# Scan phase of the vision-Mamba kernel: deferred and split carry of the previous y sum in PSUM, add_y schedule at unit-pair boundaries, earlier take_y, split doubling DMAs

A Trainium2 kernel in raw Bass, reviewed for correctness before it was run.

## The reference

~~~python
import numpy as np
import jax
import jax.numpy as jnp
def _softmax(x, axis=-1):
    return jax.nn.softmax(x, axis=axis)
def _gelu(x):
    return jax.nn.gelu(x, approximate=True)
def _silu(x):
    return jax.nn.silu(x)
def _sigmoid(x):
    return jax.nn.sigmoid(x)
def _layernorm(x, axis=-1, eps=1e-05):
    m = jnp.mean(x, axis=axis, keepdims=True)
    v = jnp.var(x, axis=axis, keepdims=True)
    return (x - m) / jnp.sqrt(v + eps)
def _scatter_add(tgt, idx, src, axis=0):
    return tgt.at[idx].add(src)
def _segment_sum(src, seg, n):
    return jax.ops.segment_sum(src, seg, n)
kernel_name = 'mk_conv_preact_d2_conv_nhwc768_r2_3e757d'
def setup_inputs(seed: int=0):
    np.random.seed(seed)
    _w = jnp.asarray
    def _rec_inputs():
        import jax
        import jax.numpy as jnp
        _gk = jax.random.key(seed)
        x = -0.0004039 + 1 * jax.random.normal(jax.random.fold_in(_gk, 1), (4, 32, 32, 384), jnp.float32)
        return x
    x = _rec_inputs()
    def _L0_conv_setup():
        import jax, jax.numpy as jnp
        import numpy as np
        B_, H_, W_, DM = (4, 32, 32, 384)
        DI = int(0.5 * DM)
        N = 16
        R = -(-DM // 16)
        K = 4
        def selective_scan(xs, dts, As, Bs, Cs, Dsk):
            u = jnp.moveaxis(xs, -1, 0)
            d = jnp.moveaxis(dts, -1, 0)
            Bt = jnp.moveaxis(Bs, -1, 0)
            Ct = jnp.moveaxis(Cs, -1, 0)
            def step(h, inp):
                u_t, d_t, B_t, C_t = inp
                dA = jnp.exp(d_t[..., None] * As)
                h = h * dA + (d_t * u_t)[..., None] * B_t[:, :, None, :]
                y = jnp.einsum('bkcn,bkn->bkc', h, C_t)
                return (h, y)
            h0 = jnp.zeros(u.shape[1:] + (As.shape[-1],), u.dtype)
            _, ys = jax.lax.scan(step, h0, (u, d, Bt, Ct))
            ys = jnp.moveaxis(ys, 0, -1)
            return ys + Dsk[None, :, :, None] * xs
        key = jax.random.key(seed)
        ks = jax.random.split(key, 8)
        s = lambda i, shape, sc=0.02: jax.random.normal(ks[i], shape, jnp.float32) * sc
        return dict(x=jax.random.normal(ks[0], (B_, H_, W_, DM), jnp.float32), in_proj_w=s(1, (2 * DI, DM)), conv_w=s(2, (DI, 1, 3, 3)), conv_b=jnp.zeros((DI,), jnp.float32), x_proj_w=s(3, (K, R + 2 * N, DI)), dt_projs_w=s(4, (K, DI, R)), dt_projs_b=s(5, (K, DI)), A_logs=jnp.log(jnp.tile(jnp.arange(1, N + 1, dtype=jnp.float32)[None, :], (K * DI, 1))), Ds=jnp.ones((K * DI,), jnp.float32), out_norm_g=jnp.ones((DI,), jnp.float32), out_norm_b=jnp.zeros((DI,), jnp.float32), out_proj_w=s(6, (DM, DI)))
    _L0_conv_all = _L0_conv_setup()
    _L0_conv_in = {k: v for k, v in _L0_conv_all.items() if k in ('in_proj_w', 'conv_w', 'conv_b', 'x_proj_w', 'dt_projs_w', 'dt_projs_b', 'A_logs', 'Ds', 'out_norm_g', 'out_norm_b', 'out_proj_w')}
    del _L0_conv_all
    def _L1_conv_setup():
        import jax, jax.numpy as jnp
        import numpy as np
        B, H, W, C = (32, 32, 32, 384)
        E = 4
        TOPK = 2
        HD = int(C * 0.25)
        key = jax.random.key(seed)
        ks = jax.random.split(key, 7)
        x = jax.random.normal(ks[0], (B, H, W, C), dtype=jnp.float32)
        router_w = jax.random.normal(ks[1], (E, C), dtype=jnp.float32) * 0.02
        router_b = jnp.zeros((E,), dtype=jnp.float32)
        fc1_w = jax.random.normal(ks[2], (E, HD, C), dtype=jnp.float32) * (1.0 / np.sqrt(C))
        fc1_b = jax.random.normal(ks[3], (E, HD), dtype=jnp.float32) * 0.01
        fc2_w = jax.random.normal(ks[4], (E, C, HD), dtype=jnp.float32) * (1.0 / np.sqrt(HD))
        fc2_b = jax.random.normal(ks[5], (E, C), dtype=jnp.float32) * 0.01
        return {'x': x, 'router_w': router_w, 'router_b': router_b, 'fc1_w': fc1_w, 'fc1_b': fc1_b, 'fc2_w': fc2_w, 'fc2_b': fc2_b}
    _L1_conv_all = _L1_conv_setup()
    _L1_conv_in = {k: v for k, v in _L1_conv_all.items() if k in ('router_w', 'router_b', 'fc1_w', 'fc1_b', 'fc2_w', 'fc2_b')}
    del _L1_conv_all
    return {'x': x, 'L0_conv_in_proj_w': _L0_conv_in['in_proj_w'], 'L0_conv_conv_w': _L0_conv_in['conv_w'], 'L0_conv_conv_b': _L0_conv_in['conv_b'], 'L0_conv_x_proj_w': _L0_conv_in['x_proj_w'], 'L0_conv_dt_projs_w': _L0_conv_in['dt_projs_w'], 'L0_conv_dt_projs_b': _L0_conv_in['dt_projs_b'], 'L0_conv_A_logs': _L0_conv_in['A_logs'], 'L0_conv_Ds': _L0_conv_in['Ds'], 'L0_conv_out_norm_g': _L0_conv_in['out_norm_g'], 'L0_conv_out_norm_b': _L0_conv_in['out_norm_b'], 'L0_conv_out_proj_w': _L0_conv_in['out_proj_w'], 'L1_conv_router_w': _L1_conv_in['router_w'], 'L1_conv_router_b': _L1_conv_in['router_b'], 'L1_conv_fc1_w': _L1_conv_in['fc1_w'], 'L1_conv_fc1_b': _L1_conv_in['fc1_b'], 'L1_conv_fc2_w': _L1_conv_in['fc2_w'], 'L1_conv_fc2_b': _L1_conv_in['fc2_b']}
def reference(x, L0_conv_in_proj_w, L0_conv_conv_w, L0_conv_conv_b, L0_conv_x_proj_w, L0_conv_dt_projs_w, L0_conv_dt_projs_b, L0_conv_A_logs, L0_conv_Ds, L0_conv_out_norm_g, L0_conv_out_norm_b, L0_conv_out_proj_w, L1_conv_router_w, L1_conv_router_b, L1_conv_fc1_w, L1_conv_fc1_b, L1_conv_fc2_w, L1_conv_fc2_b):
    import jax
    import jax.numpy as jnp
    def _L0_conv_ref(x, in_proj_w, conv_w, conv_b, x_proj_w, dt_projs_w, dt_projs_b, A_logs, Ds, out_norm_g, out_norm_b, out_proj_w):
        import jax, jax.numpy as jnp
        import numpy as np
        B_, H_, W_, DM = (4, 32, 32, 384)
        DI = int(0.5 * DM)
        N = 16
        R = -(-DM // 16)
        K = 4
        def selective_scan(xs, dts, As, Bs, Cs, Dsk):
            u = jnp.moveaxis(xs, -1, 0)
            d = jnp.moveaxis(dts, -1, 0)
            Bt = jnp.moveaxis(Bs, -1, 0)
            Ct = jnp.moveaxis(Cs, -1, 0)
            def step(h, inp):
                u_t, d_t, B_t, C_t = inp
                dA = jnp.exp(d_t[..., None] * As)
                h = h * dA + (d_t * u_t)[..., None] * B_t[:, :, None, :]
                y = jnp.einsum('bkcn,bkn->bkc', h, C_t)
                return (h, y)
            h0 = jnp.zeros(u.shape[1:] + (As.shape[-1],), u.dtype)
            _, ys = jax.lax.scan(step, h0, (u, d, Bt, Ct))
            ys = jnp.moveaxis(ys, 0, -1)
            return ys + Dsk[None, :, :, None] * xs
        B, H, W, _ = x.shape
        L = H * W
        xz = x @ in_proj_w.T
        xh, z = jnp.split(xz, 2, axis=-1)
        xc = jnp.transpose(xh, (0, 3, 1, 2))
        xc = jax.lax.conv_general_dilated(xc, conv_w, (1, 1), 'SAME', feature_group_count=DI)
        xc = jax.nn.silu(xc + conv_b[None, :, None, None])
        x_flat = xc.reshape(B, DI, L)
        x_t = jnp.transpose(xc, (0, 1, 3, 2)).reshape(B, DI, L)
        x_hwwh = jnp.stack([x_flat, x_t], 1)
        xs = jnp.concatenate([x_hwwh, jnp.flip(x_hwwh, -1)], 1)
        x_dbl = jnp.einsum('bkdl,kcd->bkcl', xs, x_proj_w)
        dts, Bs, Cs = jnp.split(x_dbl, [R, R + N], axis=2)
        dts = jnp.einsum('bkrl,kdr->bkdl', dts, dt_projs_w)
        dts = jax.nn.softplus(dts + dt_projs_b[None, :, :, None])
        As = -jnp.exp(A_logs).reshape(K, DI, N)
        out_y = selective_scan(xs, dts, As, Bs, Cs, Ds.reshape(K, DI))
        inv_y = jnp.flip(out_y[:, 2:4], -1)
        wh_y = jnp.transpose(out_y[:, 1].reshape(B, DI, W, H), (0, 1, 3, 2)).reshape(B, DI, L)
        invwh_y = jnp.transpose(inv_y[:, 1].reshape(B, DI, W, H), (0, 1, 3, 2)).reshape(B, DI, L)
        y = out_y[:, 0] + inv_y[:, 0] + wh_y + invwh_y
        y = jnp.transpose(y, (0, 2, 1)).reshape(B, H, W, DI)
        mu = y.mean(-1, keepdims=True)
        var = y.var(-1, keepdims=True)
        y = (y - mu) / jnp.sqrt(var + 1e-05) * out_norm_g + out_norm_b
        y = y * jax.nn.silu(z)
        return y @ out_proj_w.T
    def _L1_conv_ref(x, router_w, router_b, fc1_w, fc1_b, fc2_w, fc2_b):
        import jax, jax.numpy as jnp
        import numpy as np
        B, H, W, C = (32, 32, 32, 384)
        E = 4
        TOPK = 2
        HD = int(C * 0.25)
        b, h, w, c = x.shape
        xt = x.reshape(b, h * w, c)
        logits = jnp.einsum('bsc,ec->bse', xt, router_w) + router_b
        probs = jax.nn.softmax(logits, axis=-1)
        topk_w, topk_idx = jax.lax.top_k(probs, TOPK)
        topk_w = topk_w / (jnp.sum(topk_w, axis=-1, keepdims=True) + 1e-08)
        combine = jnp.sum(jax.nn.one_hot(topk_idx, E, dtype=xt.dtype) * topk_w[..., None], axis=-2)
        hmid = jax.nn.gelu(jnp.einsum('bsc,ehc->bseh', xt, fc1_w) + fc1_b, approximate=False)
        hw = hmid * combine[..., None]
        out = jnp.einsum('bseh,ech->bsc', hw, fc2_w)
        out = out + jnp.einsum('bse,ec->bsc', combine, fc2_b)
        return out.reshape(b, h, w, c)
    def _gn(v, G=32, eps=1e-05):
        B_, H_, W_, C_ = v.shape
        g = v.reshape(B_, H_, W_, G, C_ // G)
        m = jnp.mean(g, axis=(1, 2, 4), keepdims=True)
        s = jnp.var(g, axis=(1, 2, 4), keepdims=True)
        return ((g - m) / jnp.sqrt(s + eps)).reshape(v.shape)
    def _ln_c(v, eps=1e-06):
        m = jnp.mean(v, axis=-1, keepdims=True)
        s = jnp.var(v, axis=-1, keepdims=True)
        return (v - m) / jnp.sqrt(s + eps)
    def _ln_t(v, eps=1e-05):
        m = jnp.mean(v, axis=-1, keepdims=True)
        s = jnp.var(v, axis=-1, keepdims=True)
        return (v - m) / jnp.sqrt(s + eps)
    def _to_tokens(v):
        B_, H_, W_, C_ = v.shape
        return v.reshape(B_, H_ * W_, C_)
    def _from_tokens(t, like):
        return t.reshape(like.shape)
    x = x + _L0_conv_ref(_gn(x), L0_conv_in_proj_w, L0_conv_conv_w, L0_conv_conv_b, L0_conv_x_proj_w, L0_conv_dt_projs_w, L0_conv_dt_projs_b, L0_conv_A_logs, L0_conv_Ds, L0_conv_out_norm_g, L0_conv_out_norm_b, L0_conv_out_proj_w)
    x = x + _L1_conv_ref(_gn(x), L1_conv_router_w, L1_conv_router_b, L1_conv_fc1_w, L1_conv_fc1_b, L1_conv_fc2_w, L1_conv_fc2_b)
    return x
_drawn_inputs = setup_inputs
def setup_inputs(seed=0):
    import zlib
    import numpy as np
    out = dict(_drawn_inputs(seed))
    spreads = {'L0_conv_conv_b': (0.0, 0.1),
     'L0_conv_Ds': (1.0, 0.6),
     'L0_conv_out_norm_g': (1.0, 0.2),
     'L0_conv_out_norm_b': (0.0, 0.314),
     'L1_conv_router_b': (0.0, 0.1)}
    factors = {'L0_conv_x_proj_w': 64.0,
     'L0_conv_dt_projs_w': 64.0,
     'L0_conv_dt_projs_b': 64.0,
     'L0_conv_A_logs': 64.0,
     'L1_conv_fc1_b': 8.0,
     'L1_conv_fc2_b': 8.0}
    for name, (base, spread) in spreads.items():
        noise = np.random.default_rng([zlib.crc32(name.encode()), seed]).standard_normal(out[name].shape)
        drawn = base * np.exp(spread * noise) if base else spread * noise
        out[name] = jnp.asarray(drawn.astype(out[name].dtype))
    for name, factor in factors.items():
        out[name] = (out[name] * factor).astype(out[name].dtype)
    return out
~~~

## The kernel before

This version passed the check below.

Parts that the change does not touch are left out, as marked.

~~~python
from contextlib import ExitStack
import concourse.bass as bass
from concourse import mybir
F32 = mybir.dt.float32
BF16 = mybir.dt.bfloat16
ALU = mybir.AluOpType
ACT = mybir.ActivationFunctionType
AX_X = mybir.AxisListType.X
P = 128
BATCH = 4
HW = 32
L = HW * HW
C = 384
NC = C // P
GN_GROUPS = 32
DI = 192
HALF = DI - P
N = 16
R = 24
DIRS = 4
KIND = 3
PAIRS = BATCH // 2
TT = L // P
PAD = HW + 2
EXPERTS = 4
HID = 96
BANK = 512
PIECES = 3
PR = 32
KEPT = ("wout", "gam", "bet", "wr", "rb", "b1", "b2", "spread", "eyeb", "wdt", "apar", "dpar", "mask", "ones")
PROJ = 4
UNITS = 4 * BATCH
CG = 3
NP = N // 2
STEPS = NP * CG
BLK = 8
RING = 4
CROWS = 3
TRIPLES = 4
LAG = 7
ROUNDS = 3
AHEAD = 2
LN2 = 0.693147
LOG_MAX = 80.0
Y_STORED = 16 * 3
LAST_U = UNITS - 1
KINDS = (2, 0, 1)
XD = ((0, 2, 1, 3), (0, 1, 2, 3))
def need(eng, semaphore, value):
    if isinstance(value, int) and value <= 0:
        return
    eng.wait_ge(semaphore, value)
def neighbours(chunk):
    assert C // GN_GROUPS <= P
    return [c for c in range(NC) if abs(c - chunk) <= 1]
def halves():
    return [slice(q * BANK, (q + 1) * BANK) for q in range(L // BANK)]
def unit_of(u):
    return u // 4, u // 2 % 2, u % 2
def chunks_of(u):
    order = [("Z", ch) for ch in range(4)] + [("BT", 0)]
    if u % 2 == 0:
        order += [("UT", ch) for ch in range(4)]
    return order + [("DUP", i) for i in range(4)]
CHUNK = {}
for _u in range(UNITS):
    for _what in chunks_of(_u):
        CHUNK[(_u, *_what)] = len(CHUNK)
def chunk_slot(what, i):
    return {"Z": 0, "BT": 4, "UT": 5, "DUP": 16}[what] + i
def u_load(b, what):
    return 3 * b + ("flat", "turned", "skip").index(what)
def by_block(t):
    return t.rearrange("p (j k) -> p k j", k=BLK)
def turned_from(t):
    return t.rearrange("p (j k w) -> p k w j", k=BLK, w=HW)
def turned_to(t):
    return t.rearrange("p (k w j) -> p k w j", k=BLK, w=HW)
def load_rows(sp, d, keep, shared, u):
    b, o, s = unit_of(u)
# ... lines 81 to 83 left out
def load_u(sp, d, keep, shared, b, what):
    part = slice(b % 2 * HALF, (b % 2 + 1) * HALF)
    src = d["u"][b // 2] if what == "skip" else d["ub"][b // 2, ("flat", "turned").index(what)]
    sp.dma_start(keep["u01"][:], src[b % 2]).then_inc(shared["u_in"], 16)
    for lh in range(2):
        dst, rest = keep["u2"][lh * HALF:(lh + 1) * HALF], src[2, part]
        if what == "skip":
            sp.dma_start(dst, rest[:, halves()[lh]]).then_inc(shared["u_in"], 16)
        else:
            sp.dma_start(dst.rearrange("c (k j) -> c k j", k=BLK),
                         rest.rearrange("c (k r j) -> c k r j", k=BLK, r=2)[:, :, lh]).then_inc(shared["u_in"], 16)
def round_cols(r):
    return slice(r * BANK, (r + 1) * BANK)
def tokens(t, blk):
    return t[:, blk * P:(blk + 1) * P]
class Units:
    def __init__(self, nc, ctx, keep, ys, shared):
        def sb(name, shape, dt=F32):
            return ctx.enter_context(nc.sbuf_tensor("m_" + name, shape, dt))
        def sem(name):
            return ctx.enter_context(nc.semaphore("m_" + name))
# ... lines 105 to 108 left out
        self.lnz = flat["y1"][:, 0:ROUNDS * BANK]
        self.dup = (ys["y1"], sb("dup", [P, CG, L]))
        self.wz = flat["y1"][:, ROUNDS * BANK:]
        self.ut = sb("ut", [P, BLK, DI])
        self.dtut = sb("dtut", [P, 2, BLK, DI])
        self.bt = sb("bt", [P, 2, N, BLK])
        self.amin = sb("amin", [P, UNITS // BATCH * STEPS])
        self.aneg = sb("aneg", [P, UNITS // BATCH * STEPS])
        self.dsum = sb("dsum", [P, 2])
        self.dd = keep["area"][:].rearrange("p a l -> p (a l)").rearrange("p (n k j) -> p n k j", n=N, k=BLK)
        self.pm = ctx.enter_context(nc.psum_tensor("m_pm", [P, BANK], F32))
# ... lines 120 to 136 left out
        self.b_row = sem("b_row")
        self.dup_in = [sem(f"dup_in{g}") for g in range(CG)]
    def build_d(self, eng, tt, u, piece):
        eng.wait_ge(self.chunk_taken, CHUNK[u, "BT", 0] + 1)
        need(eng, self.b_row, STEPS * (u - 1) + 6 * (piece + 1) if u else 0)
        rows_n = slice(4 * piece, 4 * piece + 4)
        shape = [P, 4 * BLK, HALF]
        tt(self.dd[:, rows_n].rearrange("p n k j -> p (n k) j"),
           self.bt[:, u % 2, rows_n].rearrange("p n k -> p (n k)").unsqueeze(2).broadcast_to(shape),
           self.keep["mask"][:].unsqueeze(1).broadcast_to(shape), ALU.mult).then_inc(self.d_odd if piece % 2 else self.d_even, 1)
    def double(self, sp, u, groups):
        for g in groups:
            sp.wait_ge(self.chunk_taken, CHUNK[u, "DUP", 1 if g < 2 else 3] + 1)
# ... lines 150 to 152 left out
    def chunk(self, pe, u, what, i):
        b, o, s = unit_of(u)
        pm, rows, u01, u2, eye = self.pm, self.keep["rows"], self.keep["u01"], self.keep["u2"], self.keep["eye"]
        need(pe, self.chunk_taken, CHUNK[u, what, i])
        if what == "Z":
            pe.wait_ge(self.shared["rows_in"], 16 * 2 * (u + 1))
            for x in range(2):
                mm = pe.matmul(pm[:, x * DI:(x + 1) * DI], tokens(rows[0:R + 1], 2 * i + x), self.keep["wdt"][:, o + 2 * s],
                               start=True, stop=True)
        if what == "BT":
            for blk in range(BLK):
                mm = pe.transpose(pm[:, blk * N:(blk + 1) * N], tokens(rows[PR:PR + N], blk), eye[PR:PR + N, PR:PR + N])
        if what == "UT":
            pe.wait_ge(self.shared["u_in"], 16 * 3 * (u_load(b, ("flat", "turned")[o]) + 1))
            for lh in range(2):
                part = slice(lh * HALF, (lh + 1) * HALF)
                for x in range(2):
                    blk = 2 * i + x
                    pe.matmul(pm[part, x * DI + P:(x + 1) * DI], u2[part, blk * HALF:(blk + 1) * HALF], eye[part, part],
                              start=True, stop=True)
                mm = pe.transpose(pm[:, lh * DI:lh * DI + P], tokens(u01[:], 2 * i + lh), eye[:])
        if what == "DUP":
            pe.wait_ge(self.dt_ready, ROUNDS * (u + 1))
            r, chans = i % 2, slice(0, P) if i < 2 else slice(P, DI)
            here = slice(r * HALF, (r + 1) * HALF)
            for blk in range(BLK):
                mm = pe.transpose(pm[0:chans.stop - chans.start, blk::BLK], self.dt_of[here, blk, chans], eye[here, here])
        mm.then_inc(self.chunk_done, 1)
    def take_chunk(self, act, u, what, i):
# ... lines 182 to 195 left out
        if what == "DUP":
            cols = halves()[i % 2]
            if i < 2:
                nc.scalar.copy(self.dup[u % 2][HALF:P, 1, cols], pm[HALF:P])
            dst, src = self.dup[u % 2][0:HALF, 0 if i < 2 else 2, cols], pm[0:HALF]
        nc.scalar.copy(dst, src).then_inc(self.chunk_taken, 1)
    def exponent(self, act, u, part):
        nc, zs, ez = self.nc, self.zs, self.ez
        if part == 0:
            act.wait_ge(self.chunk_taken, CHUNK[u, "Z", 3] + 1)
            nc.scalar.activation(ez, zs, ACT.Abs).then_inc(self.abs_ready, 1)
        if part == 1:
            act.wait_ge(self.abs_ready, u + 1)
            nc.scalar.activation(ez, ez, ACT.Exp, scale=-1.0).then_inc(self.exp_ready, 1)
        if part == 2:
            act.wait_ge(self.exp_ready, u + 1)
            nc.scalar.activation(self.wz, ez, ACT.Identity, bias=1.0).then_inc(self.w_ready, 1)
    def build_rows(self, act, u, piece, lo, hi):
        if lo == 0:
            act.wait_ge(self.chunk_taken, CHUNK[u, "BT", 0] + 1)
            need(act, self.b_row, STEPS * (u - 1) + 6 * (piece + 1) if u else 0)
        for at in range(lo, min(hi, 4 * BLK)):
            n, blk = 4 * piece + at // BLK, at % BLK
            row = self.nc.scalar.activation(self.dd[:, n, blk], self.keep["mask"][:], ACT.Identity,
                                            scale=self.bt[:, u % 2, n, blk:blk + 1])
# ... lines 221 to 228 left out
class Norm:
    def __init__(self, nc, ctx, keep, ys):
        def sb(name, shape):
            return ctx.enter_context(nc.sbuf_tensor("n_" + name, shape, F32))
        def sem(name):
            return ctx.enter_context(nc.semaphore("n_" + name))
# ... lines 235 to 269 left out
    def spread_of(self, dve):
        for t in range(TT):
            for b in range(2):
                last = self.nc.vector.bn_aggr(self.mv[:, t, b], self.st[:, t, b])
        last.then_inc(self.stat_ready, 1)
    def root(self, act, pair):
        act.wait_ge(self.eps_ready, 1)
# ... lines 277 to 283 left out
    def normalise(self, act, pair):
        act.wait_ge(self.shift_ready, pair + 1)
        for t in range(TT):
            for b in range(2):
                last = self.nc.scalar.activation(self.yt[:, t, b], self.yt[:, t, b], ACT.Identity,
                                                 scale=self.scale[:, t, b:b + 1], bias=self.shift[:, t, b:b + 1])
            last.then_inc(self.normal, 1)
    def gate(self, dve, pair, half):
        ts = slice(half * TT // 2, (half + 1) * TT // 2)
# ... lines 293 to 303 left out
def head(nc, d, keep, keep_from, ys, m, shared):
    with ExitStack() as ctx:
        def sb(name, shape, dt=F32):
            return ctx.enter_context(nc.sbuf_tensor("h_" + name, shape, dt))
        def sem(name):
            return ctx.enter_context(nc.semaphore("h_" + name))
# ... lines 310 to 331 left out
        big = [ctx.enter_context(nc.psum_tensor(f"h_big{i}", [P, L], F32)) for i in range(2)]
        pz = [ctx.enter_context(nc.psum_tensor(f"h_pz{i}", [P, BANK], F32)) for i in range(2)]
        pst = ctx.enter_context(nc.psum_tensor("h_pst", [P, BANK], F32))
# ... lines 335 to 359 left out
        U_STORED = 16 * KIND
# ... lines 361 to 436 left out
        def _(pe):
            pe.wait_ge(weights_in["eye"], 16)
            def big_for(*use):
                at = order.index(use)
# ... lines 441 to 550 left out
        def _(act):
# ... lines 552 to 562 left out
            def fill_xpad(pair, kind):
# ... lines 564 to 566 left out
                nc.scalar.copy(xpad[:, kind, 1:HW + 1, 1:HW + 1],
                               big_of("X", pair, kind)[:].rearrange("p (h w) -> p h w", h=HW)).then_inc(xpad_ready, 1)
            def silu_z(pair, tiles):
                for t in tiles:
# ... lines 571 to 587 left out
            def take_xd(pair, at):
# ... lines 589 to 592 left out
                if o:
                    nc.scalar.copy(turned_to(dst[0:3 * PR]), turned_from(src[0:3 * PR]))
                    nc.scalar.copy(dst[3 * PR:P].rearrange("p (w h) -> p w h", w=HW),
                                   src[3 * PR:P, :].rearrange("p (h w) -> p w h", h=HW)).then_inc(xd_taken, 1)
                else:
                    nc.scalar.copy(dst[0:3 * PR].rearrange("p (k j) -> p k j", k=BLK), by_block(src[0:3 * PR]))
# ... lines 599 to 658 left out
        def convolve(eng, pair, kind, taps=range(9)):
            eng.wait_ge(weights_in["conv_p"], 16)
            eng.wait_ge(xpad_ready, pair * KIND + KINDS.index(kind) + 1)
            need(eng, xb_ready, 2 * KIND * (pair - 1) + 2 * KINDS.index(kind) + 2 if pair else 0)
            out = acc[:, kind].rearrange("p (h w) -> p h w", h=HW)
            for tap in taps:
                view = xpad[:, kind, tap // 3:tap // 3 + HW, tap % 3:tap % 3 + HW]
                w = conv_p[:, kind, tap:tap + 1]
                if tap == 0:
# ... lines 668 to 672 left out
        def _(dve):
            chain = ctx.enter_context(nc.semaphore("h_chain"))
# ... lines 675 to 680 left out
            def channel_stats(b):
                for c in range(NC):
                    dve.wait_ge(xt_ready, b * NC + c + 1)
                    for h, q in enumerate(halves()):
                        last = nc.vector.bn_stats(st[:, c, h], xt[b % 2][:, c, q])
                    link(last)
                    last = nc.vector.bn_aggr(mv[:, b, c], st[:, c].rearrange("p a s -> p (a s)"))
                last.then_inc(chan_stats, 1)
            def about_group(b):
                dve.wait_ge(chan_stats, b + 1)
# ... lines 691 to 695 left out
            def normalise(b):
# ... lines 697 to 699 left out
                for c in range(NC):
                    last = nc.vector.tensor_scalar(xn[b % 2][:, c], xt[b % 2][:, c], gmean[:, b, c:c + 1],
                                                   rstd[:, b, c:c + 1], ALU.subtract, ALU.mult)
                last.then_inc(xn_ready, 1)
            channel_stats(0)
            about_group(0)
# ... lines 706 to 739 left out
        def _(pool):
            nc.gpsimd.memset(xpad[:], 0.0).then_inc(borders, 1)
            pool.wait_ge(shared["kept_in"], 16 * len(KEPT))
            pool.wait_ge(turned, NC * BATCH)
            for piece in range(2):
                m.build_d(pool, nc.gpsimd.tensor_tensor, 0, piece)
def scan(nc, d, keep, ys, m, norm, shared):
    with ExitStack() as ctx:
        def sb(name, shape, dt=F32):
            return ctx.enter_context(nc.sbuf_tensor("s_" + name, shape, dt))
        def sem(name):
            return ctx.enter_context(nc.semaphore("s_" + name))
        eye, u01, u2 = (keep[k] for k in ("eye", "u01", "u2"))
        m.wz = sb("wz", [P, ROUNDS * BANK])[:]
        zs, ez, wz, pm, dd, dtut = m.zs, m.ez, m.wz, m.pm, m.dd, m.dtut
        aneg, dsum, dup = m.aneg, m.dsum, m.dup
        a = sb("a", [P, RING, L])
        h = sb("h", [P, TRIPLES * CG, L])
        crow = sb("crow", [P, CROWS, L])
        y01, y2 = ys["y01"], ys["y2"]
        pb = ctx.enter_context(nc.psum_tensor("s_pb", [P, 2, L], F32))
        py = ctx.enter_context(nc.psum_tensor("s_py", [P, L], F32))
        py2 = ctx.enter_context(nc.psum_tensor("s_py2", [P, BANK], F32))
# ... lines 763 to 770 left out
        hc_ready = sem("hc_ready")
        y_added = sem("y_added")
        y_taken = sem("y_taken")
        y_carried = sem("y_carried")
        block = ctx.enter_context(nc.Block())
        LAST = UNITS * STEPS
        U_LOADED = 16 * 3
# ... lines 778 to 782 left out
        def _(sp):
            def load_crow(n):
                u = n // NP
                b, o, s = unit_of(u)
                need(sp, hc_ready, 2 * (n - CROWS + 1))
                for par in range(2):
                    row = d["xd"][b, o, 3 * PR + s * N + 2 * (n % NP) + par]
                    sp.dma_start(crow[par * HALF:(par + 1) * HALF, n % CROWS], row.partition_broadcast(HALF))\
                      .then_inc(crow_in[n % CROWS], 16)
            def store_y(b):
                sp.wait_ge(y_taken, 2 * (taken(b, 1) + 1))
                part = slice(b % 2 * HALF, (b % 2 + 1) * HALF)
                sp.dma_start(d["y"][b // 2, b % 2], y01[:]).then_inc(y_stored[b // 2], 16)
                rows = d["y"][b // 2, 2, part].rearrange("c (h x w) -> x c h w", x=2, w=HW // 2)
                for x in range(2):
                    sp.dma_start(rows[x], y2[x * HALF:(x + 1) * HALF].rearrange("c (h w) -> c h w", w=HW // 2))\
                      .then_inc(y_stored[b // 2], 16)
            for u in range(UNITS):
                b, o, s = unit_of(u)
                for n in range(NP):
                    load_crow(u * NP + n)
                    if n == 0 and u + 1 < UNITS:
                        sp.wait_ge(chunk_done, CHUNK[u, "BT", 0] + 1)
                        load_rows(sp, d, keep, shared, u + 1)
                        if s == 1 and o == 0:
                            sp.wait_ge(chunk_done, CHUNK[u - 1, "UT", 3] + 1)
                            load_u(sp, d, keep, shared, b, "turned")
                        if s == 1 and o == 1:
                            sp.wait_ge(y_taken, 2 * (taken(b, 0) + 1))
                            load_u(sp, d, keep, shared, b + 1, "flat")
                    if n == 3 and s == 0 and o == 0 and u:
                        store_y(b - 1)
                    if n == 0 and u == LAST_U:
                        sp.wait_ge(y_stored[0], 2 * Y_STORED)
                        sp.wait_ge(dtu_ready, UNITS)
                        sp.wait_ge(dt_ready, ROUNDS * UNITS)
                        sp.wait_ge(chunk_done, len(CHUNK))
                        sp.dma_start(ys["y0"][:], d["y"][0].rearrange("t p l -> p t l")).then_inc(norm.y_in, 16)
                    if n == 6 and u == LAST_U:
                        sp.wait_ge(norm.yt_done, TT)
                        sp.dma_start(norm.sz.rearrange("p t b c -> p t (b c)"), d["sz"][0]).then_inc(norm.sz_in, 16)
                    if n == 5 and s == 1 and o == 0:
                        sp.wait_ge(chunk_done, CHUNK[u + 1, "UT", 3] + 1)
                        load_u(sp, d, keep, shared, b, "skip")
                    if n == 7 and u + 1 < UNITS:
                        m.double(sp, u + 1, range(CG))
            store_y(BATCH - 1)
        @block.tensor
        def _(pe):
            def spread_b(u, i):
                n, g = i // CG, i % CG
                step = u * STEPS + i
                if i == 0:
                    pe.wait_ge(dtu_ready, u + 1)
                if i % 6 == 0:
                    piece = i // 6
                    pe.wait_ge(d_odd if piece % 2 else d_even, 2 * u + piece // 2 + 1)
                need(pe, h_ready, step - 1)
                for blk in range(BLK):
                    for r in range(2):
                        here = slice(r * HALF, (r + 1) * HALF)
                        for par in range(2):
                            mm = pe.matmul(pb[par * HALF:(par + 1) * HALF, step % 2, r * BANK + blk:(r + 1) * BANK:BLK],
                                           dtut[here, u % 2, blk, g * HALF:(g + 1) * HALF], dd[here, 2 * n + par, blk],
                                           start=True, stop=True)
                mm.then_inc(b_row, 1)
            def carry(b):
                for x, q in enumerate(halves()):
                    pe.matmul(py[:, q].rearrange("p (w h) -> p w h", h=HW), eye[:],
                              y01[:].rearrange("p (h w) -> p w h", w=HW)[:, x * HW // 2:(x + 1) * HW // 2], start=True, stop=False)
                for apart in range(2):
                    for x in range(2):
                        lh = x ^ apart
                        here, cols = slice(lh * HALF, (lh + 1) * HALF), slice(x * HW // 2, (x + 1) * HW // 2)
                        mm = pe.matmul(py2[x * HALF:(x + 1) * HALF].rearrange("p (w h) -> p w h", h=HW)[:, :, lh * HW // 2:(lh + 1) * HW // 2],
                                       eye[here, here], y2[here].rearrange("p (h w) -> p w h", w=HW)[:, cols], start=(apart == 0), stop=False)
                    mm.then_inc(y_carried, 1)
                    pe.wait_ge(y_carried, 2 * b + apart + 1)
            def add_y(n, part):
                b, o, s = unit_of(n // NP)
                first, last = n % (2 * NP) == 0, n % (2 * NP) == 2 * NP - 1
                if first and part == 0:
                    need(pe, y_taken, 2 * taken(b, o))
                    if o == 1:
                        carry(b)
                at = n % TRIPLES * CG
                pe.wait_ge(hc_ready, 2 * n + (1 if part == 0 else 2))
                need(pe, y_added, CG * n + part)
                for r in range(2):
                    here = slice(r * HALF, (r + 1) * HALF)
                    into = (part + r) % CG
                    opens, closes = first and o == 0 and part == (0, 0, 1)[into], last and part == (2, 1, 2)[into]
                    for x in range(2):
                        if into < 2:
                            dst, src = py[x * HALF:(x + 1) * HALF, halves()[into]], h[here, at + x, halves()[into]]
                        else:
                            dst, src = py2[x * HALF:(x + 1) * HALF], h[here, at + 2, halves()[x]]
                        mm = pe.matmul(dst, eye[here, here], src, start=opens, stop=closes)
                mm.then_inc(y_added, 1)
            for u in range(UNITS):
                for i in range(STEPS):
                    step = u * STEPS + i
                    spread_b(u, i)
                    if step >= LAG:
                        add_y((step - LAG) // CG, (step - LAG) % CG)
                    if u + 1 < UNITS:
                        for what in chunks_of(u + 1):
                            if chunk_slot(*what) == i:
                                m.chunk(pe, u + 1, *what)
                    elif 6 <= i < 6 + TT:
                        t = i - 6
                        if t == 0:
                            pe.wait_ge(norm.y_in, 16)
                            pe.wait_ge(chunk_taken, len(CHUNK))
                        need(pe, norm.yt_taken, t)
                        norm.turn(pe, pm, t)
            for step in range(LAST - LAG, LAST):
                add_y(step // CG, step % CG)
        @block.scalar
        def _(act):
            def logarithm(u, r):
                act.wait_ge(exp_ready, u + 1)
                act.wait_ge(chunk_taken, CHUNK[u, "DUP", 0])
                need(act, dt_ready, ROUNDS * u + r)
                nc.scalar.activation(pm[:], ez[:, round_cols(r)], ACT.Ln, bias=1.0).then_inc(ln_ready, 1)
            def share(k):
                return 4 * BLK * k // 12
            def decay(step):
                u, i = step // STEPS, step % STEPS
                n, g = i // CG, i % CG
                b, o, s = unit_of(u)
                if n == 0:
                    act.wait_ge(dup_in[g], 16 * (u + 1))
                need(act, h_ready, step - RING + 1)
                col = ((o + 2 * s) * CG + g) * NP + n
                nc.scalar.activation(a[:, step % RING], dup[u % 2][:, g], ACT.Exp, scale=aneg[:, col:col + 1]).then_inc(a_ready, 1)
            def take_y(b):
                act.wait_ge(y_added, CG * NP * 4 * (b + 1))
                act.wait_ge(y_carried, 2 * (b + 1))
                nc.scalar.copy(y01[:].rearrange("p (h w) -> p h w", w=HW), py[:].rearrange("p (w h) -> p h w", h=HW)).then_inc(y_taken, 1)
                nc.scalar.copy(y2[:].rearrange("p (h w) -> p h w", w=HW // 2), py2[:].rearrange("p (w h) -> p h w", h=HW)).then_inc(y_taken, 1)
            act.preload_act_table_set("natural_log_exp_and_others")
            for step in range(AHEAD):
                decay(step)
            for u in range(UNITS):
                b, o, s = unit_of(u)
                for i in range(STEPS):
                    step = u * STEPS + i
                    if step + AHEAD < LAST:
                        decay(step + AHEAD)
                    if u + 1 < UNITS:
                        for what in chunks_of(u + 1):
                            if chunk_slot(*what) == i:
                                m.take_chunk(act, u + 1, *what)
                        if 4 <= i < 7:
                            m.exponent(act, u + 1, i - 4)
                        if i in (9, 11, 13):
                            logarithm(u + 1, (i - 9) // 2)
                        if 6 <= i < 18:
                            m.build_rows(act, u + 1, 0, share(i - 6), share(i - 5))
                        if i >= 18:
                            m.build_rows(act, u + 1, 2, share(i - 18), share(i - 17))
                    if i < 6:
                        m.build_rows(act, u, 2, share(i + 6), share(i + 7))
                    if i == 6 and s == 0 and o == 0 and u:
                        take_y(b - 1)
                    if u == LAST_U and 6 <= i < 6 + TT:
                        norm.take(act, pm, 0, i - 6).then_inc(norm.yt_taken, 1)
            norm.root(act, 0)
            norm.normalise(act, 0)
            take_y(BATCH - 1)
        @block.vector
        def _(dve):
            def softplus(u, r, part):
                at = round_cols(r)
                count = ROUNDS * u + r + 1
                if part == 0:
                    dve.wait_ge(w_ready, u + 1)
                    dve.wait_ge(ln_ready, count)
                    nc.vector.scalar_tensor_tensor(pm[:], wz[:, at], -1.0, pm[:], ALU.add, ALU.subtract).then_inc(short_ready, 1)
                if part == 1:
                    dve.wait_ge(short_ready, count)
                    nc.vector.tensor_tensor(pm[:], ez[:, at], pm[:], ALU.subtract).then_inc(log_ready, 1)
                if part == 2:
                    dve.wait_ge(log_ready, count)
                    nc.vector.scalar_tensor_tensor(pm[:], ez[:, at], LN2, pm[:], ALU.mult, ALU.max).then_inc(floor_ready, 1)
                if part == 3:
                    dve.wait_ge(floor_ready, count)
                    nc.vector.scalar_tensor_tensor(zs[:, at], zs[:, at], 0.0, pm[:], ALU.max, ALU.add).then_inc(dt_ready, 1)
            def take_y(b):
                dve.wait_ge(y_added, CG * NP * (4 * b + 2))
                dve.wait_ge(u_in, U_LOADED * (u_load(b, "skip") + 1))
                if b:
                    dve.wait_ge(y_stored[(b - 1) // 2], Y_STORED * ((b - 1) % 2 + 1))
                nc.vector.scalar_tensor_tensor(y01[:], u01[:], dsum[:, 0:1], py[:], ALU.mult, ALU.add).then_inc(y_taken, 1)
                nc.vector.scalar_tensor_tensor(y2[:], u2[:], dsum[:, 1:2], py2[:], ALU.mult, ALU.add).then_inc(y_taken, 1)
            def step_h(step):
                s, n = step // STEPS % 2, step // CG
                dve.wait_ge(b_row, step + 1)
                dve.wait_ge(a_ready, step + 1)
                need(dve, y_added, CG * (n - TRIPLES + 1))
                f = flow(s)
                nc.vector.tensor_tensor_scan(h[:, step % (TRIPLES * CG), f], a[:, step % RING, f], pb[:, step % 2, f], 0.0,
                                             ALU.mult, ALU.add).then_inc(h_ready, 1)
            for u in range(UNITS):
                b, o, s = unit_of(u)
                for i in range(STEPS):
                    step_h(u * STEPS + i)
                    if i == 6 and s == 0 and o == 1:
                        take_y(b)
                    if u + 1 < UNITS:
                        if 9 <= i < 15:
                            softplus(u + 1, (i - 9) // 2, (i - 9) % 2 * 2)
                            softplus(u + 1, (i - 9) // 2, (i - 9) % 2 * 2 + 1)
                        if i == 15:
                            m.times_u(dve, u + 1)
                    if u == LAST_U and i == 0:
                        nc.vector.memset(norm.eps[:], 1e-5).then_inc(norm.eps_ready, 1)
                    if u == LAST_U and 8 <= i < 8 + TT:
                        dve.wait_ge(norm.yt_taken, i - 8 + 1)
                        last = norm.stats(dve, i - 8)
                        if i == 8 + TT - 1:
                            norm.link(dve, last)
                    if u == LAST_U and i == 16:
                        norm.spread_of(dve)
                    if u == LAST_U and i == STEPS - 2:
                        norm.coefficients(dve, 0)
            norm.gate(dve, 0, 0)
        @block.gpsimd
        def _(pool):
            def times_c(n, groups):
                at, c = n % TRIPLES * CG, crow[:, n % CROWS]
                pool.wait_ge(crow_in[n % CROWS], 32 * (n // CROWS + 1))
                pool.wait_ge(h_ready, CG * n + groups.stop)
                here = h[:, at + groups.start:at + groups.stop]
                nc.gpsimd.tensor_tensor(here, here, c.unsqueeze(1).broadcast_to([P, groups.stop - groups.start, L]),
                                        ALU.mult).then_inc(hc_ready, 1)
            for u in range(UNITS):
                for n in range(NP):
                    times_c(u * NP + n, range(0, 2))
                    times_c(u * NP + n, range(2, CG))
                    if n == 1:
                        m.build_d(pool, nc.gpsimd.tensor_tensor, u, 3)
                    if n == 4 and u + 1 < UNITS:
                        m.build_d(pool, nc.gpsimd.tensor_tensor, u + 1, 1)
def tail(nc, d, keep, ys, norm, shared):
    with ExitStack() as ctx:
        def sb(name, shape, dt=F32):
            return ctx.enter_context(nc.sbuf_tensor("t_" + name, shape, dt))
        def sem(name):
            return ctx.enter_context(nc.semaphore("t_" + name))
        eye, gavg, wout, gam, bet, wr, rb, b1, b2, spread, eyeb = (
            keep[k] for k in ("eye", "gavg", "wout", "gam", "bet", "wr", "rb", "b1", "b2", "spread", "eyeb"))
        w1, w2 = sb("w1", [P, NC, C]), sb("w2", [P, NC, C])
        yg = sb("yg", [P, KIND, L])
# ... lines 1038 to 1064 left out
        big = [ctx.enter_context(nc.psum_tensor(f"t_big{i}", [P, L], F32)) for i in range(2)]
        small = [ctx.enter_context(nc.psum_tensor(f"t_small{i}", [P, BANK], F32)) for i in range(3)]
        stat = ctx.enter_context(nc.psum_tensor("t_stat", [P, BANK], F32))
# ... lines 1068 to 1097 left out
        def stage(b):
# ... lines 1099 to 1103 left out
            between = [("STA", 2), ("STA", 3), ("STB", 2), ("STB", 3), ("LG", 1)] if b == 0 else []
            steps += [("LG", b + 1)] if nxt and b else []
            for t in range(TT):
                steps += between[t:t + 1] + [("F2", b, t)]
# ... lines 1108 to 1125 left out
        projected = [(b, c) for b in range(2) for c in range(NC)] + [(b, c) for c in range(NC) for b in range(2, BATCH)]
        sums = [s for s in order if s[0] in ("STA", "STB", "LG")]
        def read(step):
            what, b = step
# ... lines 1130 to 1166 left out
        def _(pe):
# ... lines 1168 to 1263 left out
            for step in order:
# ... lines 1265 to 1269 left out
                if step in sums and sums.index(step):
                    pe.wait_ge(*read(sums[sums.index(step) - 1]))
                work[step[0]](*step[1:])
        @block.scalar
# ... lines 1274 to 1345 left out
        def _(dve):
            chain = ctx.enter_context(nc.semaphore("t_chain"))
# ... lines 1348 to 1352 left out
            V = nc.vector
            def residual(b, c):
# ... lines 1355 to 1363 left out
                if c == NC - 1:
                    last.then_inc(chan_stats, 1)
            def group_means(b):
                dve.wait_ge(chan_stats, b + 1)
# ... lines 1368 to 1373 left out
            def normalise(b):
# ... lines 1375 to 1378 left out
                for c in range(NC):
                    last = V.tensor_scalar(xn[:, b % 2, c], x1[:, b, c], gmean[:, b, c:c + 1], rstd[:, b, c:c + 1], ALU.subtract, ALU.mult)
                last.then_inc(xn_ready, 1)
            def route(b):
                def wide(x):
# ... lines 1384 to 1464 left out
def kept(nc, ctx, d):
    def sb(name, shape, dt=F32):
        return ctx.enter_context(nc.sbuf_tensor("k_" + name, shape, dt))
# ... lines 1468 to 1487 left out
def bass_vision_mamba_moe(nc, x, eye, win, wx, gavg, conv_p, ones, wdt, apar, dpar, mask, wout, ln_g, ln_b, wr, rb, w1, b1, w2, b2, spread, eyeb, out):
    def scratch(name, shape, dt=F32):
        return nc.dram_tensor("scratch_" + name, shape, dt, kind="Internal").ap()
# ... lines 1491 to 1497 left out
    with ExitStack() as ctx:
        keep, keep_from = kept(nc, ctx, d)
        def sem(name):
            return ctx.enter_context(nc.semaphore(name))
# ... lines 1502 to 1506 left out
        def sb(name, shape):
            return ctx.enter_context(nc.sbuf_tensor("y_" + name, shape, F32))
# ... lines 1509 to 1515 left out
def lay_out(np, a):
# ... lines 1517 to 1558 left out
    b2[:, 0:PIECES * EXPERTS] = np.tile(a["L1_conv_fc2_b"], (PIECES, 1))
# ... lines 1560 to 1562 left out
    spread[0:PIECES * EXPERTS] = np.tile(np.arange(EXPERTS)[:, None] == e[None, :], (PIECES, 1))
# ... lines 1564 to 1566 left out
_INS = ["x", "eye", "win", "wx", "gavg", "conv_p", "ones", "wdt", "apar", "dpar", "mask", "wout", "ln_g", "ln_b", "wr", "rb", "w1", "b1", "w2",
        "b2", "spread", "eyeb"]
def kernel(**inputs):
# ... lines 1570 to 1578 left out
    for name in _INS:
        a = _np.ascontiguousarray(laid[name])
        arrays[f"in_{name}_dram"] = a
        args.append(nc.dram_tensor(f"in_{name}_dram", a.shape, _mybir.dt.from_np(a.dtype), kind="ExternalInput").ap())
    args.append(nc.dram_tensor("out_0_dram", (BATCH, HW, HW, C), F32, kind="ExternalOutput").ap())
# ... lines 1584 to 1587 left out
~~~

## The change

The change removes a stall on the tensor engine where the y accumulators change hands between directions. The tensor engine holds back the first `add_y` calls of each new accumulation for one step, so that `take_y` can empty `py` and `py2` while `spread_b` goes on, and it catches up at step 9. The earlier y sum is no longer written first by a large `carry`. The first `add_y` matmuls open the banks, and `carry` adds the stored sum in six small pieces over steps 10 to 15. The scalar engine runs `take_y` earlier in its step, and the sync queue doubles channel groups 0 and 1 one slot sooner.

~~~diff
--- before.py
+++ after.py
@@ -37,8 +37,10 @@
 RING = 4
 CROWS = 3
 TRIPLES = 4
 LAG = 7
+CAUGHT_UP = 9
+CARRIED = 6
 ROUNDS = 3
 AHEAD = 2
 LN2 = 0.693147
 LOG_MAX = 80.0
@@ -823,10 +825,12 @@
                         sp.dma_start(norm.sz.rearrange("p t b c -> p t (b c)"), d["sz"][0]).then_inc(norm.sz_in, 16)
                     if n == 5 and s == 1 and o == 0:
                         sp.wait_ge(chunk_done, CHUNK[u + 1, "UT", 3] + 1)
                         load_u(sp, d, keep, shared, b, "skip")
+                    if n == 6 and u + 1 < UNITS:
+                        m.double(sp, u + 1, range(2))
                     if n == 7 and u + 1 < UNITS:
-                        m.double(sp, u + 1, range(CG))
+                        m.double(sp, u + 1, range(2, CG))
             store_y(BATCH - 1)
         @block.tensor
         def _(pe):
             def spread_b(u, i):
@@ -845,47 +849,61 @@
                             mm = pe.matmul(pb[par * HALF:(par + 1) * HALF, step % 2, r * BANK + blk:(r + 1) * BANK:BLK],
                                            dtut[here, u % 2, blk, g * HALF:(g + 1) * HALF], dd[here, 2 * n + par, blk],
                                            start=True, stop=True)
                 mm.then_inc(b_row, 1)
-            def carry(b):
-                for x, q in enumerate(halves()):
-                    pe.matmul(py[:, q].rearrange("p (w h) -> p w h", h=HW), eye[:],
-                              y01[:].rearrange("p (h w) -> p w h", w=HW)[:, x * HW // 2:(x + 1) * HW // 2], start=True, stop=False)
-                for apart in range(2):
+            def carry(b, piece):
+                first = CG * NP * 4 * b + CG * NP * 2
+                pe.wait_ge(y_added, first + CAUGHT_UP + 2 + piece - LAG)
+                if piece < 4:
+                    q, w = halves()[piece // 2], piece % 2
+                    mm = pe.matmul(py[:, q].rearrange("p (w h) -> p w h", h=HW)[:, w * HW // 4:(w + 1) * HW // 4], eye[:],
+                                   y01[:].rearrange("p (h w) -> p w h", w=HW)[:, piece * HW // 4:(piece + 1) * HW // 4],
+                                   start=False, stop=False)
+                else:
                     for x in range(2):
-                        lh = x ^ apart
+                        lh = x ^ (piece - 4)
                         here, cols = slice(lh * HALF, (lh + 1) * HALF), slice(x * HW // 2, (x + 1) * HW // 2)
                         mm = pe.matmul(py2[x * HALF:(x + 1) * HALF].rearrange("p (w h) -> p w h", h=HW)[:, :, lh * HW // 2:(lh + 1) * HW // 2],
-                                       eye[here, here], y2[here].rearrange("p (h w) -> p w h", w=HW)[:, cols], start=(apart == 0), stop=False)
-                    mm.then_inc(y_carried, 1)
-                    pe.wait_ge(y_carried, 2 * b + apart + 1)
+                                       eye[here, here], y2[here].rearrange("p (h w) -> p w h", w=HW)[:, cols], start=False, stop=False)
+                mm.then_inc(y_carried, 1)
+                pe.wait_ge(y_carried, CARRIED * b + piece + 1)
             def add_y(n, part):
                 b, o, s = unit_of(n // NP)
                 first, last = n % (2 * NP) == 0, n % (2 * NP) == 2 * NP - 1
                 if first and part == 0:
                     need(pe, y_taken, 2 * taken(b, o))
-                    if o == 1:
-                        carry(b)
                 at = n % TRIPLES * CG
                 pe.wait_ge(hc_ready, 2 * n + (1 if part == 0 else 2))
                 need(pe, y_added, CG * n + part)
                 for r in range(2):
                     here = slice(r * HALF, (r + 1) * HALF)
                     into = (part + r) % CG
-                    opens, closes = first and o == 0 and part == (0, 0, 1)[into], last and part == (2, 1, 2)[into]
+                    opens, closes = first and part == (0, 0, 1)[into], last and part == (2, 1, 2)[into]
                     for x in range(2):
                         if into < 2:
                             dst, src = py[x * HALF:(x + 1) * HALF, halves()[into]], h[here, at + x, halves()[into]]
                         else:
                             dst, src = py2[x * HALF:(x + 1) * HALF], h[here, at + 2, halves()[x]]
                         mm = pe.matmul(dst, eye[here, here], src, start=opens, stop=closes)
                 mm.then_inc(y_added, 1)
+            def sums(u, i):
+                at = u * STEPS + i - LAG
+                held = u > 0 and u % 2 == 0
+                if at < 0 or held and i == LAG:
+                    return []
+                if held and LAG < i < CAUGHT_UP:
+                    return [at - 1]
+                if held and i == CAUGHT_UP:
+                    return [at - 1, at]
+                return [at]
             for u in range(UNITS):
                 for i in range(STEPS):
                     step = u * STEPS + i
                     spread_b(u, i)
-                    if step >= LAG:
-                        add_y((step - LAG) // CG, (step - LAG) % CG)
+                    for summed in sums(u, i):
+                        add_y(summed // CG, summed % CG)
+                    if u % 4 == 2 and CAUGHT_UP < i <= CAUGHT_UP + CARRIED:
+                        carry(u // 4, i - CAUGHT_UP - 1)
                     if u + 1 < UNITS:
                         for what in chunks_of(u + 1):
                             if chunk_slot(*what) == i:
                                 m.chunk(pe, u + 1, *what)
@@ -917,9 +935,9 @@
                 col = ((o + 2 * s) * CG + g) * NP + n
                 nc.scalar.activation(a[:, step % RING], dup[u % 2][:, g], ACT.Exp, scale=aneg[:, col:col + 1]).then_inc(a_ready, 1)
             def take_y(b):
                 act.wait_ge(y_added, CG * NP * 4 * (b + 1))
-                act.wait_ge(y_carried, 2 * (b + 1))
+                act.wait_ge(y_carried, CARRIED * (b + 1))
                 nc.scalar.copy(y01[:].rearrange("p (h w) -> p h w", w=HW), py[:].rearrange("p (w h) -> p h w", h=HW)).then_inc(y_taken, 1)
                 nc.scalar.copy(y2[:].rearrange("p (h w) -> p h w", w=HW // 2), py2[:].rearrange("p (w h) -> p h w", h=HW)).then_inc(y_taken, 1)
             act.preload_act_table_set("natural_log_exp_and_others")
             for step in range(AHEAD):
@@ -929,8 +947,10 @@
                 for i in range(STEPS):
                     step = u * STEPS + i
                     if step + AHEAD < LAST:
                         decay(step + AHEAD)
+                    if i == 6 and s == 0 and o == 0 and u:
+                        take_y(b - 1)
                     if u + 1 < UNITS:
                         for what in chunks_of(u + 1):
                             if chunk_slot(*what) == i:
                                 m.take_chunk(act, u + 1, *what)
@@ -943,10 +963,8 @@
                         if i >= 18:
                             m.build_rows(act, u + 1, 2, share(i - 18), share(i - 17))
                     if i < 6:
                         m.build_rows(act, u, 2, share(i + 6), share(i + 7))
-                    if i == 6 and s == 0 and o == 0 and u:
-                        take_y(b - 1)
                     if u == LAST_U and 6 <= i < 6 + TT:
                         norm.take(act, pm, 0, i - 6).then_inc(norm.yt_taken, 1)
             norm.root(act, 0)
             norm.normalise(act, 0)
~~~

## The check

The check is the build for the chip, then a run in the instruction-level simulator with its race detector on. The run must end, and the outputs must be finite and agree with the reference within bounds. The ways it can end:

A. it passes
B. a data race: two accesses to the same memory (SBUF, PSUM or DRAM) that nothing orders, a PSUM bank conflict among them
C. a semaphore race: a wait that different increments can meet, or an increment or clear that is not ordered with a wait and can change what the wait sees
D. deadlock or hang: instructions wait on each other for ever, whether the build finds the cycle, the simulator stops, or the run times out
E. NaN or inf turns up in an output or on the way
F. wrong values: finite, but they differ from the reference by more than the check allows
G. a read of memory that was never written or still holds another tile's data, or an access out of bounds
H. the build refuses the kernel: no space, an operand or instruction that the hardware rules do not allow, or a check of the builder such as low-precision accumulation
I. the chip stops the program with an error

## The review, before the run

**Opening of the accumulators (`py`, two banks; `py2`, one bank).**
- `opens` no longer depends on `o`. Part 0 opens `into` 0 with r=0 and `into` 1 with r=1. Part 1 opens `into` 2 with r=1.
- Each opening covers 512 columns on both 64-partition halves, so every written-bit is set. The Trainium skill's PSUM page says a matmul without the first flag adds only where the bit is set, so the order of openings and carry decides correctness.
- In a held unit `sums` gives [] at i=7, [24u] at i=8, [24u+1, 24u+2] at i=9 and [24u+3] at i=10. No step is skipped or repeated.
- All three banks are therefore open at i=9, and the first carry piece runs at i=10. Carry with `start=False` adds everywhere.
- The previous groups are closed at n%16==15 for both values of `o`.

**Carry counts.**
- Piece p runs at i=10+p, after `add_y(24u+3+p)`. Its wait is 96b+48+9+2+p-7 = 24u+4+p with u=4b+2, which is exactly the number of `add_y` calls issued so far. It neither blocks for ever nor passes early.
- There are six increments per b. The self-wait is `CARRIED * b + piece + 1`, and the scalar engine waits for `CARRIED * (b + 1)`.
- Since carry waits for its own completion, the next `add_y` cannot overlap it. Row-tile collisions in one bank stay excluded. Pieces 4 and 5 keep the old pairing of row half and output half.

**Carry indices.** Piece p writes w rows (p//2)·16+(p%2)·8, that is p·8, and reads `piece * HW // 4` onward. The shapes are [128, 8, 32] on both sides. The `py2` slices are unchanged apart from `start`.

**`y01` and `y2`.**
- The vector engine's `take_y(b)` writes them at i=6. The tensor engine waits `need(pe, y_taken, 2 * taken(b, o))` in the first `add_y` at i=8, before any carry reads them.
- The scalar engine overwrites them only after all six carries. The next vector write waits for `y_stored`.

**Readers of `py` and `py2` against new writes.** Both versions of `take_y` wait for the last sum, which is issued at i=6. The opening matmul waits for `y_taken`. Nothing is written at i=7.

**Deadlock through the hold.**
- The tensor engine's `spread_b` at i=8 needs `h_ready` of 24u+7, met by `step_h` of i=6, which precedes `take_y` on the vector engine.
- `step_h` at i=9 to 11 needs `y_added` of only 24u. At i=12 it needs 24u+3, reached at i=9. The ring of four triples has room.

**Moved scalar `take_y`.**
- It runs at u=4b, so u+1 is odd and has no UT chunk. Slots 0–4 are already taken and DUP starts at 16.
- Decays up to 24u+8 are already issued. The last sum at i=6 needs neither `exponent` part 2 nor the new `build_rows`.

**Split doubling.**
- At n=6 the queue first loads crow 8u+6, then waits for DUP 1, produced at i=17. Neither the tensor nor the scalar engine needs crow 8u+7 by then; that row serves i=21 to 23.
- Groups 0 and 1 already waited only for DUP 1, and `dup_in` has one semaphore per group. The target buffer was last read by decays of unit u-1, which the scalar engine issued before its DUP copies.
- The body of `double` is partly hidden, but its visible wait is per group.

**Last unit.** u=15 is odd, so it is not held. The drain loop still covers LAST-7 to LAST-1, and `y_carried` ends at 24.

**Numerics.** Only the order of fp32 additions changes.

**Least trust.** The interplay of half-partition openings with full-partition, quarter-column carries deserves the least trust. The written-bits and the exact `y_added` wait close it. The old code already mixed such shapes in one group.

Chances: A 91%, B 2%, C 1%, D 3%, E 0.5%, F 1.5%, G 0.4%, H 0.5%, I 0.1%.

Forecast: A

## The result

The version passed the check. It also gave the right result on a Trainium2 chip.

## An earlier try

An earlier version of this change failed with a data race:

~~~text
PsumBankConflict: PSUM bank conflict (core 0): PE WRITE(s_py2) and the earlier PE WRITE(s_py2) both use PSUM bank 7, partitions 0-31, and nothing orders them: the earlier instruction is PE instruction #2779 and engine PE is only synchronized with PE instructions through #2744. PSUM collision: two Tensor Engine matmuls from different row tiles (stationary operands at SBUF partitions 64 and 0, tiling mode 64x64) write the same PSUM bank quadrant (partitions 0-63 and 0-63) without ordering. The PE array runs different row tiles of one tiling mode concurrently; on trn2 this is NRT error 1004 (PSUM_COLLISION) at 4 or more fp32 columns per matmul and silently wrong sums at 1-2 columns. Order the two with a semaphore wait, or put them on different banks. (neuron-cc's scheduler fences such pairs, in a pass concourse does not run; Tile serializes the accesses to each PSUM bank.)
Prior Instruction I-4428 :  PE Matmult out=[dt.float32@s_py2_set:[[512, 64], [1, 512]]] in=[dt.float32@s_h_set+794624:[[12288, 64], [1, 512]], dt.float32@k_eye_set+8256:[[128, 64], [1, 64]]] start_tensor_calc=False stop_tensor_calc=False tile_size=(64, 64) tile_position=(64, 0) 
[cut]
~~~

From that version to this one:

~~~diff
--- before.py
+++ after.py
@@ -846,19 +846,19 @@
                     for r in range(2):
                         here = slice(r * HALF, (r + 1) * HALF)
                         for par in range(2):
                             mm = pe.matmul(pb[par * HALF:(par + 1) * HALF, step % 2, r * BANK + blk:(r + 1) * BANK:BLK],
                                            dtut[here, u % 2, blk, g * HALF:(g + 1) * HALF], dd[here, 2 * n + par, blk],
                                            start=True, stop=True)
                 mm.then_inc(b_row, 1)
             def carry(b, piece):
                 first = CG * NP * 4 * b + CG * NP * 2
-                pe.wait_ge(y_added, first + CAUGHT_UP + 1 + piece - LAG)
+                pe.wait_ge(y_added, first + CAUGHT_UP + 2 + piece - LAG)
                 if piece < 4:
                     q, w = halves()[piece // 2], piece % 2
                     mm = pe.matmul(py[:, q].rearrange("p (w h) -> p w h", h=HW)[:, w * HW // 4:(w + 1) * HW // 4], eye[:],
                                    y01[:].rearrange("p (h w) -> p w h", w=HW)[:, piece * HW // 4:(piece + 1) * HW // 4],
                                    start=False, stop=False)
                 else:
                     for x in range(2):
                         lh = x ^ (piece - 4)
                         here, cols = slice(lh * HALF, (lh + 1) * HALF), slice(x * HW // 2, (x + 1) * HW // 2)
~~~

## Which parts matter

Each of these was run through the same check:

- the change without its part at lines 886 to 921 (from `if step >= LAG:`) of the kernel before: deadlocked ("DeadlockException: Deadlock detected! / simulate(): machine quiescent with 9 timeline(s) still parked — deadlock: /   core 0 I-1376: parked on SemWait { wait: SyncWait { sync_type: semaphore, id: 184, ant_name: Some("s_y_taken"), wait_mode: sem_ge_imm, wait_value: Some(4), wait_reg: None }, receive_overhead_ns: 0 }")

## Why

**Row tiles on `py2`.** This was the riskiest place, and the earlier try decides it. With u = 4b+2, `first` is 24u. Carry piece p runs at i = 10+p, right after that trip's `add_y(24u+3+p)`. By then 24u+4+p sums have been issued, and the printed wait `first + CAUGHT_UP + 2 + piece - LAG` equals 24u+4+p.

The earlier try had `+ 1`, so it waited for 24u+3+p and left the newest `add_y` unordered with the piece. Piece 4 follows `add_y(24u+7)`, which is part 1. Its r = 1 half has `into` 2, so it writes `py2` from row tile 64. Piece 4 with x = 0 has lh = 0 and writes partitions 0-63 of the same bank from row tile 0. The tool named exactly that pair: "stationary operands at SBUF partitions 64 and 0".

The instruction numbers agree. If #2744 is the last matmul of piece 3, then 32 `spread_b` matmuls and three `add_y` matmuls lead to #2779. That try was not stopped at pieces 0 to 3. Those use the whole `eye[:]`, while the message speaks of row tiles of one tiling mode.

**The other side of each piece.** `pe.wait_ge(y_carried, CARRIED * b + piece + 1)` keeps the next `add_y` behind the piece. Without it, piece 4 with x = 1 (row tile 64, partitions 64-127) would meet the next part 2 at r = 0, x = 1 (row tile 0, same bank and partitions). Not run.

**Opening before adding.** `opens` now holds for both values of `o`. Part 0 opens both `py` banks and part 1 opens `py2`, over all 512 columns and both partition halves. `sums` issues parts 0 to 2 at i = 8 and 9, and carry starts at i = 10 with `start=False`. The Trainium skill's PSUM page says such a matmul adds only where the written-bit is set. On a chip, had the `o == 0` condition stayed, the bits would still be set from the earlier group and the new sums would land on the old ones, giving wrong values. Not run.

**Schedule and count together.** Leaving out lines 886 to 921 removes three things: the held schedule, the only call of `carry`, and the new count in the scalar `take_y`. The scalar wait then reads `y_carried` ≥ 2(b+1), and nothing increments that semaphore.

At u = 4, the scalar `take_y(0)` stands at i = 6. It comes before the tensor engine's first `add_y` of that unit, at i = 7 in the unheld order. If `taken` numbers the pairs 2b+o (its lines are left out), that `add_y` waits for `y_taken` ≥ 4. The sync queue's `store_y(0)`, at n = 3 of unit 4, waits for the same value. Both wait for the scalar engine, which waits for carries that never come. The printed waiter has value 4; its engine is not named.

**The hold does not close a cycle.** In a held unit of kind u = 4b+2, the vector `take_y` stands after `step_h` of i = 6. It needs 24u sums, the last issued at i = 6 on the tensor engine. The tensor engine waits for `y_taken` only at i = 8, and its `spread_b` there needs `step_h` only through i = 6. `step_h` first needs 24u+3 sums at i = 12, and those are issued by i = 9.

**What stays open.** The left-out part does not show that the hold alone is needed. The moved scalar `take_y` and the split doubling were not run separately; beyond the run of the whole version, their safety rests on the code.

## On a chip

The version gave the right result on a Trainium2 chip, so little stays open; one right result does not show that every timing is free of a collision. The Trainium skill's PSUM page says two row tiles writing one bank and quadrant can raise error 1004 or give silently wrong sums, so the ordering of the carry pieces against the sums rests on the two waits in `carry`, which the race detector checked.

## The review in hindsight

The forecast of a pass was right. The deciding step was the count that the carry wait "is exactly the number of `add_y` calls issued so far", together with the remark that the wait on its own completion keeps the next `add_y` from overlapping. The earlier try missed that count by one and failed on precisely this hazard.

One flaw is real. The review placed the least trust in the written-bits across half-partition openings and full-partition carries. The place that broke in the earlier try was the ordering of row tiles on `py2`. The review did name the exact `y_added` wait and said that row-tile collisions in one bank stay excluded, but of pieces 4 and 5 it said that they "keep the old pairing" without naming the part and row tile of the sum that each one follows. Pairing piece 4 with part 1 at r = 1 would have shown how little room that wait has.

## What to carry to other kernels

When one large PSUM write is split into pieces and interleaved with other matmuls on the same engine, recount for each piece how many increments of the semaphore the matmuls issued before it make (here one per `add_y` of four matmuls), and check that the wait equals that number; one less leaves the newest group unordered. Different row tiles of one tiling mode that write the same bank and quadrant need a wait or an explicit drain between them, even on one engine. When the pieces change how often a semaphore rises, change the code that raises it and every wait on it together: the run that left out the held schedule, the call of `carry` and the new count deadlocked.
